# A change to a kernel

A Trainium2 kernel in raw Bass. Each change is traced through the code before it is run; then its result is given, and at the end why.

## The inputs

The reference program's inputs, by name, type and shape:

~~~text
L0_attn_x: float32 [8, 512, 256]
L0_attn_w_kv_down: float32 [256, 64]
L0_attn_w_kv_up_k: float32 [64, 256]
L0_attn_w_kv_up_v: float32 [64, 256]
L0_attn_w_q_down: float32 [256, 128]
L0_attn_w_q_up: float32 [128, 256]
L0_attn_w_k_rope: float32 [256, 16]
L0_attn_w_q_rope: float32 [256, 16]
L0_attn_w_out: float32 [256, 256]
L0_ffn_W1: float32 [1024, 256]
L0_ffn_W2: float32 [256, 1024]
L0_ffn_W3: float32 [1024, 256]
L0_c: float32 [8, 256]
L0_wmod: float32 [256, 1536]
~~~

## The kernel

This version passes the check below. Parts that the changes do not touch are left out, as marked.

~~~python
import concourse.bass as bass
from concourse import mybir
from contextlib import ExitStack
def adaln_block(nc, x_in, first_in, wmod, wq_in, wb_in, w1t, w3t, w2t, trig_in, hada_in, out):
    f32 = mybir.dt.float32
    f32r = mybir.dt.float32r
    ALU = mybir.AluOpType
    ACT = mybir.ActivationFunctionType
    AX = mybir.AxisListType
    P = 128
    B, S, D = x_in.shape
    TT = S // P
    DT = D // P
    HD = trig_in.shape[0] // 4
    HEADS = D // HD
    LAT = P - trig_in.shape[0]
    HID = w1t.shape[1]
    HT = HID // P
    J = 4
    NG = HEADS // J
    STEPS = NG * TT
    LEAD = 6
    PART = 2 * HD
    MROW = 3 * PART
    SCALE = float(1.0 / (2 * HD) ** 0.5)
    EPS = 1e-5
    TILES = J * STEPS
    STACK_DMAS = 3 + 6
    LOADED = 16 * STACK_DMAS
    FW = HT * D // S
    MAXB, SCB, PVB, MISC = 0, 3, 6, 7
    GB, UB, OB = 0, 2, 4
    ctx = ExitStack()
    sem = lambda name: ctx.enter_context(nc.semaphore(name))
    sb = lambda name, shape, dt=f32: ctx.enter_context(nc.sbuf_tensor(name, shape, dt))
    flat = lambda t: t.rearrange("p a s -> p (a s)")
    with ctx:
        ps = ctx.enter_context(nc.psum_tensor("ps", [P, 8, 512], f32))
        inv_dram = nc.dram_tensor("inv_dram", (2 * J, S), f32, kind="Internal").ap()
        gates_dram = nc.dram_tensor("gates_dram", (B, 2 * D), f32, kind="Internal").ap()
# ... lines 41 to 51 left out
        Q_LO, Q_HI, K_HI, K_LO = range(4)
        kv = sb("kv", [P, S], f32r)
        trig = sb("trig", [P, S])
        rope_c, rope_s = trig, sb("rope_s", [PART, S])
# ... lines 56 to 61 left out
        QS = J * S // P
# ... lines 63 to 73 left out
        def layer(*tensors):
            with ExitStack() as region:
                return [region.enter_context(nc.sbuf_tensor(*tensor)) for tensor in tensors]
# ... lines 77 to 86 left out
        _, wmod_sb, wq_raw, wb_raw, _, hid_lo = layer(
            ("places_0_to_2", [P, (NG - 1) * J * 2 * S], f32), ("wmod_sb", [P, DT, 6 * D + 2 * D], f32),
            ("wq_raw", [P, 2 * D], f32), ("wb_raw", [P, 4 * D], f32), ("rest_of_probs", [P, 2 * J * S - 6 * D], f32),
            ("hid_lo", [P, HT, S], f32r))
        first_in_sb, wmod_a, wmod_b, w_in, trig_in_sb = (sem(n) for n in ("first_in_sb", "wmod_a", "wmod_b", "w_in", "trig_in_sb"))
# ... lines 92 to 96 left out
        consts, ones_set = sem("consts"), sem("ones_set")
# ... lines 98 to 102 left out
        pv_done, pv_copied, pv_parted = sem("pv_done"), sem("pv_copied"), sem("pv_parted")
        misc_full, tail_full = sem("misc_full"), sem("tail_full")
        kv_hi_done, kv_lo_done = sem("kv_hi_done"), sem("kv_lo_done")
        rope_mul, rope_added = sem("rope_mul"), sem("rope_added")
# ... lines 107 to 110 left out
        neg_ready, max_loaded = sem("neg_ready"), sem("max_loaded")
# ... lines 112 to 114 left out
        gate_loaded, y_gated_done, x1_done = sem("gate_loaded"), sem("y_gated_done"), sem("x1_done")
# ... lines 116 to 118 left out
        fw_scaled, fw_stage = sem("fw_scaled"), sem("fw_stage")
        gate_full, up_full, silu_done, hid_done = (sem(n) for n in ("gate_full", "up_full", "silu_done", "hid_done"))
# ... lines 121 to 123 left out
        TASKS = [
# ... lines 125 to 130 left out
        FIRST, SECOND = ("ln", "nxt"), ("cur", "ln", "nxt")
        MIDDLE, LAST = ("prev", "cur", "ln", "nxt"), ("prev", "cur", "ln", "ffn")
        class Body:
            def __init__(self, b, kinds, normalised=None):
                self.b, self.kinds = b, kinds
                self.prev, self.cur, self.nxt, self.ffn = (k in kinds for k in ("prev", "cur", "nxt", "ffn"))
                self.normalised = normalised or (b + 2, 0)
                self.tasks = [t for t in TASKS if t[2] in kinds]
            def at(self, step):
                return [t[1] for t in self.tasks if t[0] == step]
            def used(self, name):
                uses = lambda kinds: sum(t[2] in kinds for t in TASKS)
                here = [t[1] for t in self.tasks].index(name)
                if self.kinds == FIRST:
                    return here
                if self.kinds == SECOND:
                    return uses(FIRST) + here
                return self.b * uses(MIDDLE) + (uses(FIRST) + uses(SECOND) - uses(MIDDLE) + here)
# ... lines 149 to 169 left out
        def on(engine, body):
            body(Body(-1, FIRST))
            body(Body(0, SECOND))
            with engine.Fori(1, B - 2) as b:
                body(Body(b, MIDDLE))
            body(Body(B - 2, MIDDLE, (0, 1)))
            body(Body(B - 1, LAST))
        turn = [at % 3 if at < TILES - 1 else 1 for at in range(TILES)]
        ago = [next(d for d in range(1, TILES) if turn[at - d] == turn[at]) for at in range(TILES)]
        def on2(engine, body):
            body(0, True)
            with engine.Fori(1, B - 1) as b:
                body(b, True)
            body(B - 1, False)
        def wait(engine, semaphore, value):
            if not isinstance(value, int) or value > 0:
                engine.wait_ge(semaphore, value)
        def max_at(body, s):
            u = s + LEAD
            if u < STEPS:
                return (body.b, u // TT, u % TT) if body.cur else None
            return (body.b + 1, (u - STEPS) // TT, u % TT) if body.nxt else None
        def terms_of(a, b):
            return ((a[0], b[0]), (a[1], b[0]), (a[0], b[1]))
        transpose_at = lambda first_body: HT - 1 if first_body else 4
        TAIL_OUT_AT = 5
        NORMALISE_AT = 9
        block = ctx.enter_context(nc.Block())
        @block.sync
        def _(sp):
            sp.dma_start(first[:, :], first_in).then_inc(first_in_sb, 16)
            sp.dma_start(x[:, 0, :, :], x_in[0].rearrange("(t p) d -> p t d", p=P)).then_inc(x_first, 16)
            wmod_rows = wmod.rearrange("(t p) n -> p t n", p=P)
            sp.dma_start(wmod_sb[:, :, 0:2 * D], wmod_rows[:, :, 0:2 * D]).then_inc(wmod_a, 16)
            sp.dma_start(wq_raw[:, :], wq_in).then_inc(w_in, 16)
            sp.dma_start(wb_raw[:, :], wb_in).then_inc(w_in, 16)
            sp.dma_start(trig[LAT:P, :], trig_in).then_inc(trig_in_sb, 16)
            sp.dma_start(wmod_sb[:, :, 2 * D:6 * D], wmod_rows[:, :, 2 * D:6 * D]).then_inc(wmod_b, 16)
            sp.dma_start(x[:, 1, :, :], x_in[1].rearrange("(t p) d -> p t d", p=P)).then_inc(x_second, 16)
            def move(to, source, signals):
                sp.dma_start(to.bitcast(f32), source.bitcast(f32)).then_inc(signals, 16)
# ... lines 211 to 227 left out
            def load_max(n, g):
                wait(sp, neg_ready, NG * n + g + 1)
                move(stack[g][MROW:MROW + 1, :, 0, :], neg_max[:, :], max_loaded)
            def part_pv(n, g):
                i, rows = g // 2, slice(J * HD * (g % 2), J * HD * (g % 2 + 1))
                wait(sp, pv_copied, NG * n + g + 1)
                if g == 2:
                    wait(sp, attn_lo_done, DT * n)
                sp.dma_start(attn[rows, i, :], pv_sb[0:P:2, :]).then_inc(pv_parted, 16)
                sp.dma_start(sums[:, g % 2, :], pv_sb[1:P:2 * HD, :]).then_inc(pv_parted, 16)
            def spread_inverses(n, i):
                wait(sp, recip_done, DT * n + i + 1)
                sp.dma_start(inv_dram.rearrange("(a j) (r q) -> (j r) a q", a=2, q=QS), sums[:, :, :]).then_inc(inv_sent, 16)
                wait(sp, inv_sent, 16 * (DT * n + i + 1))
                sp.dma_start(inv[:, i, :], inv_dram.rearrange("h (o s) -> h o s", o=1)
                             .to_broadcast([2 * J, HD, S])).then_inc(inv_loaded, 16)
            def load_gate(row, which):
                sp.dma_start(gate_now[:, :], gates_dram[row, which * D:(which + 1) * D]
                             .rearrange("(o d) -> o d", o=1).to_broadcast([P, D])).then_inc(gate_loaded, 16)
            def body(k):
                if k.prev:
                    wait(sp, y_gated_done, 2 * (k.b - 1))
                    part_pv(k.b - 1, NG - 1)
                    load_gate(k.b - 1, 0)
                if k.cur:
                    load_stack(k.b, NG - 1, k.prev)
                    load_max(k.b, 1)
                if k.prev:
                    spread_inverses(k.b - 1, 1)
                if k.ffn:
                    sp.wait_ge(stack_loaded[NG - 1], LOADED * B)
                    sp.dma_start(w3_raw[:, :, :], w3t.rearrange("(t p) h -> p t h", p=P)).then_inc(w_loaded[1], 16)
                    sp.dma_start(w1_raw[:, :, :], w1t.rearrange("(t p) h -> p t h", p=P)).then_inc(w_loaded[0], 16)
                if k.cur:
                    part_pv(k.b, 0)
                    load_max(k.b, 2)
                if k.ffn:
                    sp.wait_ge(sc_full, TILES * k.b + J * TT)
                    sp.dma_start(w2_raw[:, :, :], w2t.rearrange("(t p) d -> p t d", p=P)).then_inc(w_loaded[2], 16)
                if k.nxt:
                    load_stack(k.b + 1, 0, k.cur)
                if k.cur:
                    part_pv(k.b, 1)
                if k.nxt:
                    load_stack(k.b + 1, 1, k.cur)
                if k.cur:
                    load_max(k.b, 3)
                    spread_inverses(k.b, 0)
                if k.nxt:
                    load_stack(k.b + 1, 2, k.cur)
                if k.cur:
                    part_pv(k.b, 2)
                    wait(sp, attn_lo_done, DT * k.b + 1)
                if k.nxt:
                    load_max(k.b + 1, 0)
                if not k.cur:
                    sp.wait_ge(gate_sb, 1)
                    sp.dma_start(gates_dram, gate_row).then_inc(gates_sent, 16)
                    for b in range(2, B):
                        sp.dma_start(x[:, b, :, :], x_in[b].rearrange("(t p) d -> p t d", p=P)).then_inc(x_rest, 16)
                    sp.dma_start(hada[:, :], hada_in).then_inc(x_rest, 16)
                    sp.wait_ge(gates_sent, 16)
# ... lines 290 to 302 left out
        def _(pe):
            def modulation(bank, chunks):
                for i, chunk in enumerate(chunks):
                    for t in range(DT):
                        col = chunk * D + t * P
                        for kt in range(DT):
                            last = nc.tensor.matmul(ps[:, bank, (i * DT + t) * B:(i * DT + t + 1) * B],
                                                    wmod_sb[:, kt, col:col + P], silu_ct[:, kt, :],
                                                    start=kt == 0, stop=kt == DT - 1)
                last.then_inc(mod_psum, 1)
# ... lines 313 to 317 left out
                last = nc.tensor.matmul(ps[:, PVB, t * D:(t + 1) * D], wq_raw[:, t * P:(t + 1) * P],
                                        wq_raw[:, D:2 * D], start=True, stop=True)
            last.then_inc(wq_psum, 1)
            def later_modulation():
                pe.wait_ge(wmod_b, 16)
                modulation(SCB, (3, 4))
                for i, chunk in enumerate((2, 5)):
                    for kt in range(DT):
                        last = nc.tensor.matmul(ps[0:B, SCB + 1, i * D:(i + 1) * D], silu_ct[:, kt, :],
                                                wmod_sb[:, kt, chunk * D:(chunk + 1) * D],
                                                start=kt == 0, stop=kt == DT - 1)
                last.then_inc(gate_psum, 1)
            def product(dst, pairs, n_terms, start=True):
                for i, (a, b) in enumerate(pairs):
                    last = nc.tensor.matmul(dst, a, b, start=start and i == 0, stop=i == n_terms - 1)
                return last
            def transposed(bank, n):
                for t in range(TT):
                    last = nc.tensor.transpose(ps[:, bank, t * P:(t + 1) * P], xn[:, t, n * P:(n + 1) * P], ident)
                return last
            def project_out(bank, n):
                for i in range(2):
                    tokens = slice((2 * n + i) * P, (2 * n + i + 1) * P)
                    pairs = [(a[:, kt, tokens], w[:, 2 + kt, :])
                             for a, w in terms_of((attn_hi, attn_lo), (wb_hi, wb_lo)) for kt in range(DT)]
                    last = product(ps[:, bank, i * D:(i + 1) * D], pairs, len(pairs))
                return last
            def prob_v(b, s):
                pg, pt = divmod(s, TT)
                wait(pe, exp_done, TILES * b + J * (s + 1))
                if pt == 0:
                    wait(pe, v_ready, NG * b + pg + 1)
                    wait(pe, pv_copied, NG * b + pg)
                for j in range(J):
                    last = nc.tensor.matmul(ps[2 * HD * j:2 * HD * (j + 1), PVB, :],
                                            v_ones[:, pt, J * pg + j, :, :].rearrange("p d o -> p (d o)"),
                                            probs[:, s % 2, j, :], start=pt == 0, stop=pt == TT - 1)
                last.then_inc(pv_done, 1)
# ... lines 356 to 396 left out
            def body(k):
                if k.kinds == SECOND:
                    pe.wait_ge(ones_set, NG)
                    pe.wait_ge(consts, 2)
                    pe.wait_ge(mod_sb, 4)
                    pe.wait_ge(gate_sb, 1)
                for s in range(STEPS):
                    g, kt = divmod(s, TT)
                    ahead = max_at(k, s)
                    if k.kinds == FIRST and s == 0:
                        pe.wait_ge(mod_sb, 2)
                    if k.kinds == FIRST and s == 3:
                        pe.wait_ge(w_hi_done, 3)
                        pe.wait_ge(w_lo_done, 2)
                        pe.wait_ge(wq_lo_done, 1)
                    if k.kinds == FIRST and s == STEPS - LEAD:
                        later_modulation()
                    def max_tile(j):
                        n, mg, qt = ahead
                        if qt == 0 and j == 0:
                            wait(pe, stack_loaded[mg], LOADED * (n + 1))
                        at = J * (TT * mg + qt) + j
                        tile = TILES * n + at
                        wait(pe, max_free, tile + (1 - ago[at]))
                        nc.tensor.matmul(ps[:, MAXB + turn[at], :], stack[mg][0:MROW, j, 0, qt * P:(qt + 1) * P],
                                         stack[mg][0:MROW, j, 1, :], start=True, stop=True).then_inc(max_full, 1)
                    def score_tile(j):
                        if kt == 0 and j == 0:
                            wait(pe, max_loaded, 16 * (NG * k.b + g + 1))
                        at = J * s + j
                        wait(pe, exp_done, TILES * k.b + (at + 1 - ago[at]))
                        nc.tensor.matmul(ps[:, SCB + turn[at], :], stack[g][0:MROW + 1, j, 1, kt * P:(kt + 1) * P],
                                         stack[g][0:MROW + 1, j, 0, :], start=True, stop=True).then_inc(sc_full, 1)
                    for half in (0, 2):
                        for j in (half, half + 1):
                            if ahead:
                                max_tile(j)
                            if k.cur:
                                score_tile(j)
                        for name in k.at(s) if half == 0 else ():
                            task(k, name)
                        if half == 0 and s > 0 and k.cur:
                            prob_v(k.b, s - 1)
                        if half == 0 and s == 0 and k.prev:
                            prob_v(k.b - 1, STEPS - 1)
            on(pe, body)
            def body2(b, nxt):
                n = b + B
                wait(pe, h_hi_done, DT * (n + 1))
                wait(pe, h_lo_done, DT * (n + 1))
                first_body = isinstance(b, int) and b == 0
                for m in range(HT):
                    cols = slice(m * P, (m + 1) * P)
                    for bank, full, read, (w_hi, w_lo), split in (
                            (GB, gate_full, silu_done, (w1_hi, w1_lo), w1_split),
                            (UB, up_full, hid_done, (w3_hi, w3_lo), w3_split)):
                        if first_body and m == 0:
                            pe.wait_ge(split, DT)
                        wait(pe, read, HT * b + m - 1)
                        pairs = [(w[:, kt, cols], h[:, kt, :])
                                 for w, h in terms_of((w_hi, w_lo), (h_hi, h_lo)) for kt in range(DT)]
                        product(ps[:, bank + m % 2, :], pairs, len(pairs)).then_inc(full, 1)
                        if first_body and m == 0 and bank == GB:
                            prob_v(B - 1, STEPS - 1)
                    if first_body and m == TAIL_OUT_AT:
                        pe.wait_ge(attn_lo_done, DT * B)
                        pe.wait_ge(fw_scaled, FW)
                        pe.wait_ge(pv_copied, NG * B)
                        for i, bank in enumerate((MISC, PVB)):
                            project_out(bank, i).then_inc(tail_full, 1)
                    if m == transpose_at(first_body) and nxt:
                        wait(pe, out_free, TT * b)
                        wait(pe, xn_done, 2 * (n + 2))
                        for t2 in range(DT):
                            transposed(OB + t2, t2).then_inc(t_full, 1)
                if first_body:
                    pe.wait_ge(y_gated_done, 2 * B)
                    pe.wait_ge(w2_split, DT)
                wait(pe, h_ready, DT * (n + 2) if nxt else DT * (n + 1))
                wait(pe, out_free, TT * b)
                for m in range(HT):
                    wait(pe, hid_hi_done, HT * b + m + 1)
                    wait(pe, hid_lo_done, HT * b + m + 1)
                    for t in range(TT):
                        rows = slice(t * P, (t + 1) * P)
                        for i, (h, w) in enumerate(terms_of((hid_hi, hid_lo), (w2_hi, w2_lo))):
                            last = nc.tensor.matmul(ps[:, OB + t, 0:D], h[:, m, rows], w[:, m, :],
                                                    start=m == 0 and i == 0, stop=m == HT - 1 and i == 2)
                        if m == HT - 1:
                            last.then_inc(out_full, 1)
            on2(pe, body2)
        @block.scalar
        def _(act):
# ... lines 490 to 494 left out
            act.wait_ge(wq_psum, 1)
            nc.scalar.copy(flat(wq_hi[:, :, :]), ps[:, PVB, :]).then_inc(w_hi_done, 1)
            def modulate(n, i, bank):
                if i == 0:
                    wait(act, mod_copied, n + 1)
                nc.scalar.activation(h_raw[:, i, :], ps[:, bank, :], ACT.Identity,
                                     scale=mod_now[:, 2 + i:3 + i], bias=mod_now[:, i:i + 1]).then_inc(h_ready, 1)
            def h_hi_part(n, i):
                wait(act, h_ready, DT * n + i + 1)
                nc.scalar.copy(h_hi[:, i, :], h_raw[:, i, :]).then_inc(h_hi_done, 1)
            def copy_pv(n, g):
                wait(act, pv_done, STEPS * n + TT * (g + 1))
                wait(act, pv_parted, 32 * (NG * n + g))
                nc.scalar.copy(pv_sb[:, :], ps[:, PVB, :]).then_inc(pv_copied, 1)
            def attn_hi_part(n, i):
                wait(act, norm_done, DT * n + i + 1)
                wait(act, y_gated_done, 2 * n)
                nc.scalar.copy(attn_hi[:, i, :], attn[:, i, :]).then_inc(attn_hi_done, 1)
            def body(k):
                for s in range(STEPS):
                    for j in range(J):
                        if s % TT == 0 and j == J - 1:
                            if s == 0 and k.prev:
                                copy_pv(k.b - 1, NG - 1)
                            elif s and k.cur:
                                copy_pv(k.b, s // TT - 1)
                        if (s, j) == (7, 0) and k.prev:
                            attn_hi_part(k.b - 1, 1)
                        if (s, j) == (13, 2) and k.cur:
                            attn_hi_part(k.b, 0)
                        if j == J // 2:
                            for name in k.at(s):
                                read_task(k, name)
                        if s in (1, 2) and j == 0:
                            h_hi_part(k.b + 1, s - 1)
                        if k.cur:
                            exponentials(k, s, j)
                        if k.ffn and j == J - 1:
                            split_weights(k, s)
            def exponentials(k, s, j):
                wait(act, sc_full, TILES * k.b + J * s + j + 1)
                if j == 0:
                    wait(act, pv_done, STEPS * k.b + s - 1)
                nc.scalar.activation(probs[:, s % 2, j, :], ps[:, SCB + turn[J * s + j], :], ACT.Exp, scale=SCALE).then_inc(exp_done, 1)
            def split_weights(k, s):
                for at, loaded, done, hi, raw, g in ((8, w_loaded[1], w3_hi_done, w3_hi, w3_raw, 1),
                                                     (12, w_loaded[0], w1_hi_done, w1_hi, w1_raw, 2)):
                    if s in (at, at + 1):
                        if s == at:
                            act.wait_ge(loaded, 16)
                            act.wait_ge(sc_full, TILES * k.b + J * TT * (g + 1))
                        nc.scalar.copy(hi[:, s - at, :], raw[:, s - at, :]).then_inc(done, 1)
            def read_task(k, name):
                bank = MISC
                n = int(name[-1]) if name[-1].isdigit() else 0
                if name[:2] == "hT":
                    if n == 0:
                        wait(act, x1_done, 2 * (k.b - 1))
                        wait(act, h_lo_done, DT * (k.b + 1))
                        wait(act, lo_done, 4 * (k.b + 1))
                    wait(act, misc_full, k.used(name) + 1)
                    modulate(k.b + 1, n, bank)
                elif name == "kvrope":
                    wait(act, v_evac, 2 * (k.b + 1))
                    wait(act, misc_full, k.used(name) + 1)
                    nc.scalar.copy(kv[0:LAT, :], ps[0:LAT, bank, :]).then_inc(kv_hi_done, 1)
                elif name[0] in "qk":
                    wait(act, stack_loaded[2 * n + 1], LOADED * (k.b + 1))
                    wait(act, misc_full, k.used(name) + 1)
                    nc.scalar.copy(parts[:, n, Q_HI if name[0] == "q" else K_HI, :], ps[:, bank, :]).then_inc(hi_done, 1)
                elif name[0] == "v":
                    wait(act, v_ready, NG * (k.b + 1))
                    wait(act, misc_full, k.used(name) + 1)
                    nc.scalar.copy(v_new[:, 2 * n:2 * n + 2, :], ps[:, bank, :].rearrange("p (t d) -> p t d", t=2)).then_inc(v_evac, 1)
                elif name[:4] == "maxT":
                    nb = k.b + 1 if n == 0 else k.b
                    wait(act, max_loaded, 16 * (NG * nb + n))
                    wait(act, misc_full, k.used(name) + 1)
                    nc.scalar.activation(neg_max[:, :], ps[0:J, bank, :], ACT.Copy, scale=-1.0).then_inc(neg_ready, 1)
                elif name[:2] == "fw":
                    wait(act, misc_full, k.used(name) + 1)
                    nc.scalar.activation(w2_mix[:, :, :].rearrange("p t d -> p (t d)")[:, n * S:(n + 1) * S],
                                         ps[:, bank, :], ACT.Copy, scale=float(HID ** -0.5)).then_inc(fw_scaled, 1)
            on(act, body)
            copy_pv(B - 1, NG - 1)
            def body2(b, nxt):
                first_body = isinstance(b, int) and b == 0
                for m in range(HT + 1):
                    if m < HT:
                        wait(act, gate_full, HT * b + m + 1)
                        wait(act, hid_done, HT * b + m - 1)
                        nc.scalar.activation(silu_sb[:, m % 2, :], ps[:, GB + m % 2, :], ACT.Silu).then_inc(silu_done, 1)
                    if m >= 1:
                        wait(act, hid_done, HT * b + m)
                        nc.scalar.copy(hid_hi[:, m - 1, :], hid[:, (m - 1) % 2, :]).then_inc(hid_hi_done, 1)
                    if first_body and m == TAIL_OUT_AT - 1:
                        attn_hi_part(B - 1, 1)
                    if first_body and m in (5, 6):
                        half = slice((m - 5) * HT // 2, (m - 4) * HT // 2)
                        act.wait_ge(fw_stage, 6)
                        nc.scalar.copy(w2_hi[:, half, :], w2_raw[:, half, :]).then_inc(w2_hi_done, 1)
                    if m == transpose_at(first_body) + 1 and nxt:
                        n = b + (B + 1)
                        if first_body:
                            act.wait_ge(x1_done, 2 * B)
                        else:
                            act.wait_ge(res_done, TT * b)
                        for i in range(DT):
                            wait(act, t_full, DT * b + i + 1)
                            modulate(n, i, OB + i)
                if nxt:
                    n = b + (B + 1)
                    wait(act, up_full, HT * b + HT)
                    for i in range(DT):
                        h_hi_part(n, i)
            on2(act, body2)
        @block.vector
        def _(dve):
            def statistics(n, at, t):
                nc.vector.bn_stats(stats[:, t, :], x[:, at, t, :]).then_inc(stats_done, 1)
            def aggregates(n, n_mod=None):
                wait(dve, stats_done, TT * (n + 1))
                if n_mod is not None:
                    at, part = n_mod
                    nc.vector.tensor_copy(mod_now[:, :], mod_t[:, at, 4 * part:4 * part + 4]).then_inc(mod_copied, 1)
                for t in range(TT):
                    nc.vector.bn_aggr(mean_var[:, t, :], stats[:, t, :]).then_inc(aggr_done, 1)
            nc.vector.memset(eps_c[:, :], EPS)
            nc.vector.memset(half_c[:, :], -0.5).then_inc(consts, 1)
            for g in range(2):
                nc.vector.memset(stack[g][MROW:MROW + 1, :, 1, :].bitcast(f32), 1.0).then_inc(ones_set, 1)
            dve.wait_ge(x_first, 16)
            for t in range(TT):
                statistics(0, 0, t)
            aggregates(0)
            def modulation(half, bank):
                dve.wait_ge(mod_psum, half + 1)
                modp = ps[:, bank, 0:4 * B].rearrange("p (i b) -> p b i", b=B)
                for i in range(2):
                    nc.vector.tensor_scalar(mod_t[:, :, 4 * half + 2 * i:4 * half + 2 * i + 2], modp[:, :, 2 * i:2 * i + 2],
                                            float(i), None, ALU.add).then_inc(mod_sb, 1)
            modulation(0, MISC)
            dve.wait_ge(mod_sb, 2)
            nc.vector.tensor_copy(mod_now[:, :], mod_t[:, 0, 0:4]).then_inc(mod_copied, 1)
            dve.wait_ge(rstd_done, 1)
            for t in range(TT):
                last = nc.vector.tensor_scalar(xn[:, t, :], x[:, 0, t, :], mean_var[:, t, 0:1],
                                               rstd[:, t:t + 1], ALU.subtract, ALU.mult)
                if t % 2:
                    last.then_inc(xn_done, 1)
            dve.wait_ge(w_hi_done, 3)
            nc.vector.tensor_tensor(flat(wq_lo[:, :, :]), ps[:, PVB, :], flat(wq_hi[:, :, :]).bitcast(f32), ALU.subtract).then_inc(wq_lo_done, 1)
            def later_modulation():
                modulation(1, SCB)
                dve.wait_ge(gate_psum, 1)
                gate_in = ps[0:B, SCB + 1, :]
                nc.vector.tensor_scalar(gate_sign, gate_in, 0.0, 2.0, ALU.is_ge, ALU.mult).then_inc(gate_step, 1)
                dve.wait_ge(gate_step, 1)
                nc.vector.tensor_scalar(gate_sign, gate_sign, -1.0, None, ALU.add).then_inc(gate_step, 1)
                dve.wait_ge(gate_step, 2)
                nc.vector.tensor_tensor(gate_row, gate_in, gate_sign, ALU.mult).then_inc(gate_step, 1)
                dve.wait_ge(gate_step, 3)
                nc.vector.scalar_tensor_tensor(out=gate_row, in0=gate_row, scalar=0.25, in1=gate_sign,
                                               op0=ALU.max, op1=ALU.mult).then_inc(gate_sb, 1)
                for g in (2, 3):
                    nc.vector.memset(stack[g][MROW:MROW + 1, :, 1, :].bitcast(f32), 1.0).then_inc(ones_set, 1)
            def layer_norm(n, at, part, s, j):
                if s == 0:
                    if j == 0:
                        wait(dve, h_ready, DT * n)
                    statistics(n, at, j)
                elif s == 1 and j == 0:
                    aggregates(n, (at, part))
            def invert_sums(n, i):
                wait(dve, pv_parted, 32 * (NG * n + 2 * i + 2))
                nc.vector.reciprocal(sums[:, :, :], sums[:, :, :]).then_inc(recip_done, 1)
            def normalise_attn(n, i):
                wait(dve, inv_loaded, 16 * (DT * n + i + 1))
                nc.vector.tensor_tensor(attn[:, i, :], attn[:, i, :], inv[:, i, :], ALU.mult).then_inc(norm_done, 1)
            def gate_attn(n, i, bank):
                if i == 0:
                    wait(dve, gate_loaded, 16 * (n + 1))
                ga = gate_now[:, :].rearrange("p (o d) -> p o d", o=1).to_broadcast([P, 2, D])
                nc.vector.tensor_tensor(y_gated[:, 2 * i:2 * i + 2, :], ps[:, bank, :].rearrange("p (t d) -> p t d", t=2),
                                        ga, ALU.mult).then_inc(y_gated_done, 1)
            def body(k):
                for s in range(STEPS):
                    if k.kinds == FIRST and s == STEPS - LEAD:
                        later_modulation()
                    for j in range(J):
                        if j == J // 2:
                            for name in k.at(s):
                                read_task(k, name)
                        if k.nxt and (s, j) in ((3, 3), (4, 0)):
                            read_kvrope(k, s)
                        if max_at(k, s):
                            reduce_max(*max_at(k, s), j)
                        if k.nxt and s in (NORMALISE_AT, NORMALISE_AT + 1):
                            if (s, j) == (NORMALISE_AT, 0) and k.kinds == FIRST:
                                dve.wait_ge(x_second, 16)
                            if (s, j) == (NORMALISE_AT, 0) and k.kinds == SECOND:
                                dve.wait_ge(x_rest, 16 * (B - 1))
                            layer_norm(k.b + 2, *k.normalised, s - NORMALISE_AT, j)
                        if (s, j) == (2, 0) and k.prev:
                            invert_sums(k.b - 1, 1)
                        if (s, j) == (6, 0) and k.prev:
                            normalise_attn(k.b - 1, 1)
                        if (s, j) == (10, 0) and k.cur:
                            invert_sums(k.b, 0)
                        if (s, j) == (12, 3) and k.cur:
                            normalise_attn(k.b, 0)
                    if k.ffn and s in (13, 14):
                        dve.wait_ge(w1_hi_done, s - 12)
                        nc.vector.tensor_tensor(w1_lo[:, s - 13, :], w1_raw[:, s - 13, :], w1_hi[:, s - 13, :].bitcast(f32), ALU.subtract).then_inc(w1_split, 1)
            def butterfly(stage):
                h = 1 << stage
                src, dst = (w2_mix, w2_raw) if stage % 2 == 0 else (w2_raw, w2_mix)
                a, c = (v[:, :, :].rearrange("p (n two h) d -> p n two (h d)", two=2, h=h) for v in (src, dst))
                dve.wait_ge(*((fw_stage, 2 * stage) if stage else (fw_scaled, FW)))
                nc.vector.tensor_tensor(c[:, :, 0, :], a[:, :, 0, :], a[:, :, 1, :], ALU.add).then_inc(fw_stage, 1)
                nc.vector.tensor_tensor(c[:, :, 1, :], a[:, :, 0, :], a[:, :, 1, :], ALU.subtract).then_inc(fw_stage, 1)
            def reduce_max(n, mg, qt, j):
                at = J * (TT * mg + qt) + j
                wait(dve, max_full, TILES * n + at + 1)
                nc.vector.tensor_reduce(out=maxima[mg % 2][:, qt, j:j + 1], in_=ps[:, MAXB + turn[at], :],
                                        axis=AX.X, op=ALU.max).then_inc(max_free, 1)
            def read_kvrope(k, s):
                bank = MISC
                if s == 3:
                    wait(dve, kv_hi_done, k.b + 2)
                    nc.vector.tensor_tensor(kv[LAT:P, :], ps[0:LAT, bank, :], kv[0:LAT, :].bitcast(f32), ALU.subtract).then_inc(kv_lo_done, 1)
                else:
                    nc.vector.tensor_tensor(rope_s[:, :], ps[LAT + PART:P, bank, :], trig[LAT + PART:P, :], ALU.mult).then_inc(rope_mul, 1)
            def read_task(k, name):
                bank = MISC
                n = int(name[-1]) if name[-1].isdigit() else 0
                if name == "kvrope":
                    wait(dve, rlo_done, k.b + 1)
                    wait(dve, misc_full, k.used(name) + 1)
                    if k.kinds == FIRST:
                        dve.wait_ge(trig_in_sb, 16)
                    nc.vector.tensor_tensor(rope_c[0:PART, :], ps[LAT:LAT + PART, bank, :], trig[LAT:LAT + PART, :], ALU.mult).then_inc(rope_mul, 1)
                elif name[:3] == "out":
                    wait(dve, misc_full, k.used(name) + 1)
                    if n == 0:
                        wait(dve, h_lo_done, DT * (k.b + 2))
                    gate_attn(k.b - 1, n, bank)
                elif name[0] in "qk":
                    order = 2 * n + (name[0] == "k")
                    hi, lo = (parts[:, n, i, :] for i in ((Q_HI, Q_LO) if name[0] == "q" else (K_HI, K_LO)))
                    wait(dve, stack_loaded[2 * n + 1], LOADED * (k.b + 1))
                    wait(dve, hi_done, 4 * (k.b + 1) + order + 1)
                    nc.vector.tensor_tensor(lo, ps[:, bank, :], hi.bitcast(f32), ALU.subtract).then_inc(lo_done, 1)
            on(dve, body)
            def body2(b, nxt):
                first_body = isinstance(b, int) and b == 0
                for m in range(HT + 1):
                    if m < HT:
                        wait(dve, silu_done, HT * b + m + 1)
                        wait(dve, up_full, HT * b + m + 1)
                        wait(dve, hid_lo_done, HT * b + m - 1)
                        nc.vector.tensor_tensor(hid[:, m % 2, :], ps[:, UB + m % 2, :], silu_sb[:, m % 2, :], ALU.mult).then_inc(hid_done, 1)
                    if m >= 1:
                        wait(dve, hid_hi_done, HT * b + m)
                        nc.vector.tensor_tensor(hid_lo[:, m - 1, :], hid[:, (m - 1) % 2, :],
                                                hid_hi[:, m - 1, :].bitcast(f32), ALU.subtract).then_inc(hid_lo_done, 1)
                    if first_body and m in (1, 2, 3):
                        butterfly(m - 1)
                    if first_body and m == 1:
                        invert_sums(B - 1, 1)
                    if first_body and m == TAIL_OUT_AT - 1:
                        normalise_attn(B - 1, 1)
                    if first_body and m == TAIL_OUT_AT + 1:
                        for i, bank in enumerate((MISC, PVB)):
                            dve.wait_ge(tail_full, i + 1)
                            gate_attn(B - 1, i, bank)
                    if nxt and m == 0:
                        if not first_body:
                            dve.wait_ge(x1_done, 2 * B)
                        for j in range(TT):
                            layer_norm(b + (B + 1), b + 1, 1, 0, j)
                        layer_norm(b + (B + 1), b + 1, 1, 1, 0)
                for t in range(TT):
                    wait(dve, out_full, TT * b + t + 1)
                    if t == 0:
                        wait(dve, res_done, TT * b)
                        wait(dve, gate_loaded, 16 * (B + b + 1))
                        if nxt:
                            wait(dve, h_lo_done, DT * (b + (B + 2)))
                    nc.vector.tensor_tensor(y_gated[:, t, :], ps[:, OB + t, 0:D], gate_now[:, :], ALU.mult).then_inc(out_free, 1)
            on2(dve, body2)
        @block.gpsimd
        def _(pool):
            nc.gpsimd.memset(v_ones[:, :, :, :, :], 1.0).then_inc(consts, 1)
            pool.wait_ge(consts, 2)
            def deviation(n):
                wait(pool, aggr_done, TT * (n + 1))
                wait(pool, xn_done, 2 * n)
                nc.gpsimd.tensor_tensor(var_eps[:, :], mean_var[:, :, 1], eps_c[:, :], ALU.add).then_inc(eps_added, 1)
                wait(pool, eps_added, n + 1)
                nc.gpsimd.tensor_tensor(rstd[:, :], var_eps[:, :], half_c[:, :], ALU.pow).then_inc(rstd_done, 1)
            def normalise(n, at):
                wait(pool, rstd_done, n + 1)
                for i in range(2):
                    tiles = slice(2 * i, 2 * i + 2)
                    nc.gpsimd.tensor_tensor(xn[:, tiles, :], x[:, at, tiles, :],
                                            mean_var[:, tiles, 0:1].to_broadcast([P, 2, D]), ALU.subtract).then_inc(centred, 1)
                    wait(pool, centred, 2 * (n - 1) + (i + 1))
                    nc.gpsimd.tensor_tensor(xn[:, tiles, :], xn[:, tiles, :],
                                            rstd[:, tiles].rearrange("p (t o) -> p t o", o=1).to_broadcast([P, 2, D]), ALU.mult).then_inc(xn_done, 1)
            def h_lo_parts(n):
                for i in range(DT):
                    wait(pool, h_hi_done, DT * n + i + 1)
                    nc.gpsimd.tensor_tensor(h_lo[:, i, :], h_raw[:, i, :], h_hi[:, i, :].bitcast(f32), ALU.subtract).then_inc(h_lo_done, 1)
            def attn_lo_part(n, i):
                wait(pool, attn_hi_done, DT * n + i + 1)
                wait(pool, y_gated_done, 2 * n)
                nc.gpsimd.tensor_tensor(attn_lo[:, i, :], attn[:, i, :], attn_hi[:, i, :].bitcast(f32), ALU.subtract).then_inc(attn_lo_done, 1)
            def add_attention(n, i):
                wait(pool, y_gated_done, 2 * n + i + 1)
                here = x[:, n, 2 * i:2 * i + 2, :]
                nc.gpsimd.tensor_tensor(here, here, y_gated[:, 2 * i:2 * i + 2, :], ALU.add).then_inc(x1_done, 1)
# ... lines 817 to 820 left out
            def copy_v(n, g, waits):
                wait(pool, v_evac, 2 * (n + 1))
                if waits:
                    wait(pool, pv_done, STEPS * (n - 1) + TT * (g + 1))
                new = v_new[:, :, J * HD * g:J * HD * (g + 1)].rearrange("p t (j d) -> p t j d", j=J)
                place = v_ones[:, :, J * g:J * (g + 1), :, :]
                nc.gpsimd.tensor_tensor(place[:, :, :, :, 0], new, place[:, :, :, :, 1], ALU.mult).then_inc(v_ready, 1)
            def body(k):
                if k.cur:
                    copy_v(k.b, NG - 1, k.prev)
                h_lo_parts(k.b + 1)
                if k.nxt:
                    wait(pool, stack_loaded[NG - 1], LOADED * (k.b + 1))
                    wait(pool, rope_mul, 2 * (k.b + 2))
                    turned = rope_c[0:PART, :]
                    nc.gpsimd.tensor_tensor(r_hi[:, :], turned, rope_s[:, :], ALU.add).then_inc(rhi_done, 1)
                    wait(pool, rhi_done, k.b + 2)
                    nc.gpsimd.tensor_tensor(turned, turned, rope_s[:, :], ALU.add).then_inc(rope_added, 1)
                    wait(pool, rope_added, k.b + 2)
                    nc.gpsimd.tensor_tensor(r_lo[:, :], turned, r_hi[:, :].bitcast(f32), ALU.subtract).then_inc(rlo_done, 1)
                if k.prev:
                    attn_lo_part(k.b - 1, 1)
                if k.nxt:
                    deviation(k.b + 2)
                    normalise(k.b + 2, k.normalised[0])
                if k.ffn:
                    for i in range(DT):
                        pool.wait_ge(w3_hi_done, i + 1)
                        nc.gpsimd.tensor_tensor(w3_lo[:, i, :], w3_raw[:, i, :], w3_hi[:, i, :].bitcast(f32), ALU.subtract).then_inc(w3_split, 1)
                if k.prev:
                    for i in range(2):
                        add_attention(k.b - 1, i)
                if k.cur:
                    attn_lo_part(k.b, 0)
                if k.nxt:
                    for g in range(NG - 1):
                        copy_v(k.b + 1, g, k.cur)
            on(pool, body)
            def body2(b, nxt):
                first_body = isinstance(b, int) and b == 0
                n = b + (B + 1)
                if nxt:
                    deviation(n)
                    normalise(n, b + 1)
                if first_body:
                    attn_lo_part(B - 1, 1)
                    for i in range(2):
                        add_attention(B - 1, i)
                    for i in range(2):
                        pool.wait_ge(w2_hi_done, i + 1)
                        half = slice(i * HT // 2, (i + 1) * HT // 2)
                        nc.gpsimd.tensor_tensor(w2_lo[:, half, :], w2_raw[:, half, :], w2_hi[:, half, :].bitcast(f32), ALU.subtract).then_inc(w2_split, 1)
                if nxt:
                    wait(pool, up_full, HT * b + HT)
                    h_lo_parts(n)
                for t in range(TT):
                    wait(pool, out_free, TT * b + t + 1)
                    here = x[:, b, t, :]
                    nc.gpsimd.tensor_tensor(here, here, y_gated[:, t, :], ALU.add).then_inc(res_done, 1)
            on2(pool, body2)
def kernel(**inputs):
# ... lines 882 to 885 left out
    S, HD = arr["L0_attn_x"].shape[1], arr["L0_attn_w_k_rope"].shape[1]
# ... lines 887 to 892 left out
    sign = np.tile(np.array([-1.0, 1.0], np.float32), HD // 2)[:, None]
# ... lines 894 to 897 left out
    J = 4
# ... lines 899 to 917 left out
    for name, a in data.items():
        a = np.ascontiguousarray(a)
        arrays[name] = a
        args.append(nc.dram_tensor(name, a.shape, mybir.dt.from_np(a.dtype), kind="ExternalInput").ap())
    args.append(nc.dram_tensor("out", data["x_in"].shape, mybir.dt.float32, kind="ExternalOutput").ap())
# ... lines 923 to 925 left out
~~~

## The check

Each version is built for the chip and then run in the instruction-level simulator with its race detector on. The run must end, and the outputs must be finite and agree with the reference within bounds. A version can fail by a data race, a semaphore race, a deadlock, NaN or inf, wrong values, a read of memory that it has not written, or a refusal by the build. The simulator fills memory that was never written with NaN and refuses most reads of bytes that still belong to an earlier tile. The race detector takes semaphore waits and drains, with what follows from them, as order. Queue order serves between TensorE's matmuls and transposes, except in the row-tile case below; on another engine it does not order a compute instruction's write after an earlier compute instruction's read, whatever the distance. It also counts as data races, when nothing orders them, two engines on one PSUM bank and 32-partition quadrant, reads included; two matmuls from different row tiles of one tiling mode into one bank and quadrant; and two Pool instructions in which different Q7 cores both read or both write the same 16 partitions, the cores being counted from each operand's start partition. A wait on an engine's compute instruction covers its earlier compute instructions. Most reads of SBUF or PSUM bytes last written under another tensor's name are refused, padding included.

## Change 1, to the kernel above

~~~diff
--- before.py
+++ after.py
@@ -192,8 +192,8 @@
         def terms_of(a, b):
             return ((a[0], b[0]), (a[1], b[0]), (a[0], b[1]))
         transpose_at = lambda first_body: HT - 1 if first_body else 4
-        TAIL_OUT_AT = 5
-        NORMALISE_AT = 9
+        TAIL_OUT_AT = HT - 1
+        NORMALISE_AT = [(7, 0), (7, 2), (8, 0), (8, 2), (9, 0)]
         block = ctx.enter_context(nc.Block())
         @block.sync
         def _(sp):
@@ -321,6 +321,7 @@
             def later_modulation():
                 pe.wait_ge(wmod_b, 16)
                 modulation(SCB, (3, 4))
+            def raw_gates():
                 for i, chunk in enumerate((2, 5)):
                     for kt in range(DT):
                         last = nc.tensor.matmul(ps[0:B, SCB + 1, i * D:(i + 1) * D], silu_ct[:, kt, :],
@@ -409,8 +410,10 @@
                         pe.wait_ge(w_hi_done, 3)
                         pe.wait_ge(w_lo_done, 2)
                         pe.wait_ge(wq_lo_done, 1)
-                    if k.kinds == FIRST and s == STEPS - LEAD:
+                    if k.kinds == FIRST and s == 2:
                         later_modulation()
+                    if k.kinds == FIRST and s == 5:
+                        raw_gates()
                     def max_tile(j):
                         n, mg, qt = ahead
                         if qt == 0 and j == 0:
@@ -442,6 +445,10 @@
             on(pe, body)
             def body2(b, nxt):
                 n = b + B
+                if isinstance(b, int) and b == 0:
+                    pe.wait_ge(neg_ready, NG * B)
+                else:
+                    pe.wait_ge(y_gated_done, 2 * B)
                 wait(pe, h_hi_done, DT * (n + 1))
                 wait(pe, h_lo_done, DT * (n + 1))
                 first_body = isinstance(b, int) and b == 0
@@ -460,9 +467,9 @@
                             prob_v(B - 1, STEPS - 1)
                     if first_body and m == TAIL_OUT_AT:
                         pe.wait_ge(attn_lo_done, DT * B)
-                        pe.wait_ge(fw_scaled, FW)
-                        pe.wait_ge(pv_copied, NG * B)
-                        for i, bank in enumerate((MISC, PVB)):
+                        pe.wait_ge(silu_done, HT - 1)
+                        pe.wait_ge(hid_done, HT - 1)
+                        for i, bank in enumerate((GB, UB)):
                             project_out(bank, i).then_inc(tail_full, 1)
                     if m == transpose_at(first_body) and nxt:
                         wait(pe, out_free, TT * b)
@@ -470,7 +477,6 @@
                         for t2 in range(DT):
                             transposed(OB + t2, t2).then_inc(t_full, 1)
                 if first_body:
-                    pe.wait_ge(y_gated_done, 2 * B)
                     pe.wait_ge(w2_split, DT)
                 wait(pe, h_ready, DT * (n + 2) if nxt else DT * (n + 1))
                 wait(pe, out_free, TT * b)
@@ -587,7 +593,7 @@
                     if m >= 1:
                         wait(act, hid_done, HT * b + m)
                         nc.scalar.copy(hid_hi[:, m - 1, :], hid[:, (m - 1) % 2, :]).then_inc(hid_hi_done, 1)
-                    if first_body and m == TAIL_OUT_AT - 1:
+                    if first_body and m == 4:
                         attn_hi_part(B - 1, 1)
                     if first_body and m in (5, 6):
                         half = slice((m - 5) * HT // 2, (m - 4) * HT // 2)
@@ -644,8 +650,8 @@
                     last.then_inc(xn_done, 1)
             dve.wait_ge(w_hi_done, 3)
             nc.vector.tensor_tensor(flat(wq_lo[:, :, :]), ps[:, PVB, :], flat(wq_hi[:, :, :]).bitcast(f32), ALU.subtract).then_inc(wq_lo_done, 1)
-            def later_modulation():
-                modulation(1, SCB)
+            nc.vector.memset(stack[2][MROW:MROW + 1, :, 1, :].bitcast(f32), 1.0).then_inc(ones_set, 1)
+            def guarded_gates():
                 dve.wait_ge(gate_psum, 1)
                 gate_in = ps[0:B, SCB + 1, :]
                 nc.vector.tensor_scalar(gate_sign, gate_in, 0.0, 2.0, ALU.is_ge, ALU.mult).then_inc(gate_step, 1)
@@ -656,14 +662,13 @@
                 dve.wait_ge(gate_step, 3)
                 nc.vector.scalar_tensor_tensor(out=gate_row, in0=gate_row, scalar=0.25, in1=gate_sign,
                                                op0=ALU.max, op1=ALU.mult).then_inc(gate_sb, 1)
-                for g in (2, 3):
-                    nc.vector.memset(stack[g][MROW:MROW + 1, :, 1, :].bitcast(f32), 1.0).then_inc(ones_set, 1)
-            def layer_norm(n, at, part, s, j):
-                if s == 0:
-                    if j == 0:
+                nc.vector.memset(stack[3][MROW:MROW + 1, :, 1, :].bitcast(f32), 1.0).then_inc(ones_set, 1)
+            def layer_norm(n, at, part, t):
+                if t < TT:
+                    if t == 0:
                         wait(dve, h_ready, DT * n)
-                    statistics(n, at, j)
-                elif s == 1 and j == 0:
+                    statistics(n, at, t)
+                else:
                     aggregates(n, (at, part))
             def invert_sums(n, i):
                 wait(dve, pv_parted, 32 * (NG * n + 2 * i + 2))
@@ -679,22 +684,23 @@
                                         ga, ALU.mult).then_inc(y_gated_done, 1)
             def body(k):
                 for s in range(STEPS):
-                    if k.kinds == FIRST and s == STEPS - LEAD:
-                        later_modulation()
+                    if k.kinds == FIRST and s == 2:
+                        modulation(1, SCB)
+                    if k.kinds == FIRST and s == 7:
+                        guarded_gates()
                     for j in range(J):
                         if j == J // 2:
                             for name in k.at(s):
                                 read_task(k, name)
-                        if k.nxt and (s, j) in ((3, 3), (4, 0)):
-                            read_kvrope(k, s)
                         if max_at(k, s):
                             reduce_max(*max_at(k, s), j)
-                        if k.nxt and s in (NORMALISE_AT, NORMALISE_AT + 1):
-                            if (s, j) == (NORMALISE_AT, 0) and k.kinds == FIRST:
+                        if k.nxt and (s, j) in NORMALISE_AT:
+                            t = NORMALISE_AT.index((s, j))
+                            if t == 0 and k.kinds == FIRST:
                                 dve.wait_ge(x_second, 16)
-                            if (s, j) == (NORMALISE_AT, 0) and k.kinds == SECOND:
+                            if t == 0 and k.kinds == SECOND:
                                 dve.wait_ge(x_rest, 16 * (B - 1))
-                            layer_norm(k.b + 2, *k.normalised, s - NORMALISE_AT, j)
+                            layer_norm(k.b + 2, *k.normalised, t)
                         if (s, j) == (2, 0) and k.prev:
                             invert_sums(k.b - 1, 1)
                         if (s, j) == (6, 0) and k.prev:
@@ -718,13 +724,6 @@
                 wait(dve, max_full, TILES * n + at + 1)
                 nc.vector.tensor_reduce(out=maxima[mg % 2][:, qt, j:j + 1], in_=ps[:, MAXB + turn[at], :],
                                         axis=AX.X, op=ALU.max).then_inc(max_free, 1)
-            def read_kvrope(k, s):
-                bank = MISC
-                if s == 3:
-                    wait(dve, kv_hi_done, k.b + 2)
-                    nc.vector.tensor_tensor(kv[LAT:P, :], ps[0:LAT, bank, :], kv[0:LAT, :].bitcast(f32), ALU.subtract).then_inc(kv_lo_done, 1)
-                else:
-                    nc.vector.tensor_tensor(rope_s[:, :], ps[LAT + PART:P, bank, :], trig[LAT + PART:P, :], ALU.mult).then_inc(rope_mul, 1)
             def read_task(k, name):
                 bank = MISC
                 n = int(name[-1]) if name[-1].isdigit() else 0
@@ -734,6 +733,9 @@
                     if k.kinds == FIRST:
                         dve.wait_ge(trig_in_sb, 16)
                     nc.vector.tensor_tensor(rope_c[0:PART, :], ps[LAT:LAT + PART, bank, :], trig[LAT:LAT + PART, :], ALU.mult).then_inc(rope_mul, 1)
+                    wait(dve, kv_hi_done, k.b + 2)
+                    nc.vector.tensor_tensor(kv[LAT:P, :], ps[0:LAT, bank, :], kv[0:LAT, :].bitcast(f32), ALU.subtract).then_inc(kv_lo_done, 1)
+                    nc.vector.tensor_tensor(rope_s[:, :], ps[LAT + PART:P, bank, :], trig[LAT + PART:P, :], ALU.mult).then_inc(rope_mul, 1)
                 elif name[:3] == "out":
                     wait(dve, misc_full, k.used(name) + 1)
                     if n == 0:
@@ -762,18 +764,17 @@
                         butterfly(m - 1)
                     if first_body and m == 1:
                         invert_sums(B - 1, 1)
-                    if first_body and m == TAIL_OUT_AT - 1:
+                    if first_body and m == 4:
                         normalise_attn(B - 1, 1)
                     if first_body and m == TAIL_OUT_AT + 1:
-                        for i, bank in enumerate((MISC, PVB)):
+                        for i, bank in enumerate((GB, UB)):
                             dve.wait_ge(tail_full, i + 1)
                             gate_attn(B - 1, i, bank)
                     if nxt and m == 0:
                         if not first_body:
                             dve.wait_ge(x1_done, 2 * B)
-                        for j in range(TT):
-                            layer_norm(b + (B + 1), b + 1, 1, 0, j)
-                        layer_norm(b + (B + 1), b + 1, 1, 1, 0)
+                        for t in range(TT + 1):
+                            layer_norm(b + (B + 1), b + 1, 1, t)
                 for t in range(TT):
                     wait(dve, out_full, TT * b + t + 1)
                     if t == 0:
@@ -865,11 +866,11 @@
                 if first_body:
                     attn_lo_part(B - 1, 1)
                     for i in range(2):
-                        add_attention(B - 1, i)
-                    for i in range(2):
                         pool.wait_ge(w2_hi_done, i + 1)
                         half = slice(i * HT // 2, (i + 1) * HT // 2)
                         nc.gpsimd.tensor_tensor(w2_lo[:, half, :], w2_raw[:, half, :], w2_hi[:, half, :].bitcast(f32), ALU.subtract).then_inc(w2_split, 1)
+                    for i in range(2):
+                        add_attention(B - 1, i)
                 if nxt:
                     wait(pool, up_full, HT * b + HT)
                     h_lo_parts(n)
~~~

### Trace

1. Hunks in order.
- Constants: `TAIL_OUT_AT` becomes `HT - 1`; `NORMALISE_AT` becomes five (s, j) pairs.
- PE: `later_modulation` is split. Bank SCB work moves to FIRST step 2; `raw_gates` (bank SCB+1, `gate_psum`) runs at step 5.
- PE `body2`: opening waits on `neg_ready` or `y_gated_done`; tail projection goes to GB and UB with waits on `silu_done` and `hid_done`; `fw_scaled`, `pv_copied` and the later `y_gated_done` wait go.
- ACT: `attn_hi_part` at literal m == 4.
- DVE: `stack[2]` memset in the prologue; `modulation(1, SCB)` at step 2; `guarded_gates` with the `stack[3]` memset at step 7; `layer_norm` takes t; `read_kvrope` is folded into `read_task`; tail reads move to GB and UB.
- Pool: `w2_lo` split goes ahead of `add_attention`.

2. Sizes. `project_out` fills one bank with two D-wide slices, and `ps[:, OB + t, 0:D]` for t < TT reaches bank 4+TT-1. With S = 512, TT = 4, so the output banks are 4 to 7. Two slices in one bank and TASKS-side use of `(2n+i)` fit D = 256, DT = 2. NG = HEADS/4, and `stack[3]` and `load_max(..., 3)` give NG = 4, so HEADS = 16, HD = 16, LAT = 64, PART = 32, MROW = 96, STEPS = 16. `fw_stage, 6` means three butterfly stages over HT, so HT = 8 and `TAIL_OUT_AT` = 7.

3. FIRST body, PE. At s = 2 `pe.wait_ge(wmod_b, 16)` precedes writes to bank 3; at s = 5 `raw_gates` writes bank 4 behind that wait on the same queue. FIRST has no `cur`, so no score tile uses banks 3 to 5. max tiles use banks 0 to 2. Prologue banks printed are MISC and PVB. Do SECOND's score tiles overwrite unread results? They follow `pe.wait_ge(mod_sb, 4)` and `pe.wait_ge(gate_sb, 1)`, which come after DVE's reads.

4. FIRST body, DVE. At s = 2 it waits `mod_psum` 2, which PE raises at its own s = 2 with no demand on a later DVE event. At s = 7 it waits `gate_psum`, raised at PE s = 5. FIRST's max tiles start at s = 10, so neither position can stall a bank turn. `gate_sb` now arrives earlier; SP waits for it after `load_max(0, 0)`, which needs later steps anyway. No cycle.

5. Ones rows. `stack[3]` appears to share bytes with `wmod_sb`: places 0 to 2 come first in that layer, and DT*8D = 4096 words equals J*2*S. Does the memset of row 96 overwrite weights still to be read? It follows `dve.wait_ge(gate_psum, 1)` on the last matmul that reads them; the Trainium skill's TensorE page says matmuls complete in program order, so `later_modulation` is covered too. `stack[2]` sits under the padding named `places_0_to_2`; no printed prologue tensor occupies it, though some layer lines are left out. The increments total 2 + 1 + 1 = 4, which meets `pe.wait_ge(ones_set, NG)`.

6. Layer norm. t runs 0 to 3 at (7,0), (7,2), (8,0), (8,2), then aggregates at (9,0). t == 0 waits `h_ready` at DT*(k.b+2), which needs this body's hT0 and hT1. ACT runs `h_hi_part(k.b + 1, s - 1)` at s = 1, 2, needing the same h parts, so they are finished well before step 7. The same wait covers reads of `mod_now`, and transposes that follow earlier use of `mean_var` and `xn`. `x_second` and `x_rest` are still waited for at t == 0. In body B-2 the rows are x[0]; its addition belongs to body 1, and with B = 8 the hT task in body 6 waits `x1_done` at 10 before `h_ready`. `body2` calls all five t values.

7. kvrope. DVE now waits `kv_hi_done` at k.b+2 inside its task, before its reductions for j = 2. Can this close a cycle? ACT reaches its kvrope copy at j == 2 of the same step, after exponentials 0 and 1. Those need score tiles 0 and 1, which sit behind max tiles 0 and 1 on PE; these need reductions from earlier turns, already issued by DVE. PE's task follows tiles 0 and 1, so ACT's `misc_full` is met. The cycle does not form. ACT reads partitions 0 to 63 of MISC while DVE reads 64 to 95: different quadrants, which the Trainium skill's PSUM page permits. DVE reads 0 to 63 only after `kv_hi_done`. The `rope_s` product remains last, so a later wait on `rope_mul` covers all three reads. `bank_read` and `task_before` are left out and unchanged.

8. Tail projection. At m = 7 PE's products use banks 1 and 3; the projection uses 0 and 2, last written at m = 6. `silu_done` 7 covers ACT's read of bank 0 for m = 0 to 6; `hid_done` 7 covers DVE's read of bank 2. Both arise before anything that needs the projection. `attn_lo_done` DT*B comes from Pool after deviation and normalise, fed by DVE m = 0 and by the normalisation at m = 4. DVE's loop reaches m = 8, so `m == TAIL_OUT_AT + 1` is executed.

9. Deadlock at m = 8. ACT copies `hid_hi` for m = 7 before `act.wait_ge(x1_done, 2 * B)`. DVE then gets `hid_hi_done` 8, writes `hid_lo`, waits `tail_full`, and gates. Pool does `w2_lo`, whose `w2_hi_done` arrives from ACT m = 5, 6 after DVE m = 1 to 3, then `add_attention`. That frees ACT, whose modulation meets PE's `h_ready` at DT*(B+2). Transposes for `t_full` were issued at m = 7. The chain ends.

10. Removed waits. Output matmuls write banks 4 to 7. Bank 6: ACT's `copy_pv` leads through `pv_copied`, the DMAs, `pv_parted`, the reciprocal and `norm_done` to `attn_lo_done`, which PE awaits. Bank 7: the `fw` reads lead through `fw_scaled`, the butterflies and `w2_hi_done` to `w2_split`, which PE awaits; the maxT reads are covered by `neg_ready` NG*B. Banks 4 and 5: `prob_v(B - 1, STEPS - 1)` waits for all exponentials, and ACT's reads of the transposes come before `h_ready`. Each removed wait has a substitute.

11. Next body. b = 1 starts with `y_gated_done` 2*B, all of whose increments are in the first body, so banks 0 and 2 have been read before m = 0 rewrites them. Bank 1 at m = 1 waits `silu_done` 8; bank 3 waits `hid_done` 8. In the first body `neg_ready` NG*B is reached in LAST, before any `body2` work.

12. `y_gated`. DVE's output gating for t == 0 waits `h_lo_done` DT*(B+2), which Pool raises after `add_attention` in its new place, so its reads are ordered. The moved `w2_lo` writes are no longer behind the projection; a conflict would need `w2_lo` to share bytes with `attn_hi`, `attn_lo`, `wb_hi` or `wb_lo`, and that allocation is left out.

13. Weighing. No fault appears in the printed lines. The riskiest new access is the projection into banks 0 and 2, closed by `pe.wait_ge(silu_done, HT - 1)` and `pe.wait_ge(hid_done, HT - 1)` before it and `pe.wait_ge(y_gated_done, 2 * B)` after. The remaining doubt is unseen sharing of bytes around `w2_lo` and `stack[2]`, which would be a data race. The forecast is that the version passes.

Verdict before the run: it passes the check (chance of passing: 80 in 100).

### Result

The version passed the check.

## Why change 1 passed

A near version failed with a data race:

~~~text
RaceCondition: Single-core race (core 0)
WRITE(stack3) without proper synchronization with prior op WRITE(wmod_sb) that updates wmod_b to 16, but this WRITE only waited on wmod_b >= 0. The prior op is SDMA packets on HWDGE queue of SP (qSPDynamicHW) engines 0,1,2,3,4,5,6,7,8,9,10,11,12,13,14,15 (#6 on engine 0).
Prior Instruction I-58 :  SP DMACopy out=[dt.float32@wmod_sb_set+512:[[4096, 128], [2048, 2], [1, 1024]]] in=[dt.float32@wmod_set+512:[[1536, 128], [196608, 2], [1, 1024]]] queue=qSPDynamicHW mode=Copy oob_is_err=True cce_op=AluOpType.bypass single_packet=False ant_dge_precooked=True  update:S[wmod_b]+=16
[cut]
~~~

From that version to this one:

~~~diff
--- before.py
+++ after.py
@@ -651,6 +651,5 @@
             dve.wait_ge(w_hi_done, 3)
             nc.vector.tensor_tensor(flat(wq_lo[:, :, :]), ps[:, PVB, :], flat(wq_hi[:, :, :]).bitcast(f32), ALU.subtract).then_inc(wq_lo_done, 1)
-            for g in (2, 3):
-                nc.vector.memset(stack[g][MROW:MROW + 1, :, 1, :].bitcast(f32), 1.0).then_inc(ones_set, 1)
+            nc.vector.memset(stack[2][MROW:MROW + 1, :, 1, :].bitcast(f32), 1.0).then_inc(ones_set, 1)
             def guarded_gates():
                 dve.wait_ge(gate_psum, 1)
@@ -664,4 +663,5 @@
                 nc.vector.scalar_tensor_tensor(out=gate_row, in0=gate_row, scalar=0.25, in1=gate_sign,
                                                op0=ALU.max, op1=ALU.mult).then_inc(gate_sb, 1)
+                nc.vector.memset(stack[3][MROW:MROW + 1, :, 1, :].bitcast(f32), 1.0).then_inc(ones_set, 1)
             def layer_norm(n, at, part, t):
                 if t < TT:
@@ -687,5 +687,5 @@
                     if k.kinds == FIRST and s == 2:
                         modulation(1, SCB)
-                    if k.kinds == FIRST and s == 9:
+                    if k.kinds == FIRST and s == 7:
                         guarded_gates()
                     for j in range(J):
~~~

`stack[3]` shares bytes with `wmod_sb`, the message shows, so its ones row must not be set while the modulation weights are still arriving or being read. In the near version the vector queue set rows for `g in (2, 3)` in its prologue, before any wait that implied `wmod_b`. The message says so: WRITE(stack3) "only waited on wmod_b >= 0", against the DMA that raises `wmod_b` to 16. Its offset 512 is 2D, and its 1024 columns are 4D: the second weights load.

This version leaves only `stack[2]` there and sets `stack[3]` inside `guarded_gates`, behind `dve.wait_ge(gate_psum, 1)`. That increment sits on the last matmul of `raw_gates`. PE runs it at step 5, after `pe.wait_ge(wmod_b, 16)` at step 2. So the memset follows both the DMA's full count and the last weight read; the TensorE page has matmuls complete in program order. The rule, in the code and the message, is that such a memset may overwrite another tensor's bytes only after waits or drains, with what follows from them, that cover their last write and read.

The kernel before the change kept both memsets at the end of `later_modulation`, behind the same `gate_psum` wait. `ones_set` still reaches 4: two, then one, then one.

On a chip. No chip run of this version is shown, and a pass in the simulator leaves that open.

The trace in hindsight. The forecast was right. Step 5 decided it: it derived the overlap from DT*8D = 4096 = J*2*S and closed the `stack[3]` memset with `dve.wait_ge(gate_psum, 1)`; step 3 supplies the `wmod_b` wait that orders the DMA itself. The message confirms the overlap and the row pitch of 4096.

One clause of step 11 is false: the increments of `y_gated_done` up to 2*B are not all in the first `body2`. Only the last two are, from `gate_attn(B - 1, i, bank)`; the others come from the `out` tasks of the earlier bodies. The conclusion of step 11 holds, because those last two are the reads of banks 0 and 2. Steps 5 and 12 rested partly on left-out allocations, step 7 on left-out `bank_read` and `task_before`. The pass settles, for the simulator, the doubts over shared bytes under `stack[2]` and around the earlier `w2_lo` writes: no race was reported there.

To carry over. When a memset moves earlier in a kernel whose tensors share bytes, find every earlier tenant of those bytes and check that the writing engine's own waits imply that tenant's last DMA and last read.
